# A change to a kernel

A Trainium2 kernel in Tile for eight cores. Each change is traced through the code before it is run; then its result is given, and at the end why.

## The inputs

From the reference program:

~~~python
kernel_name = 'mk_seq_preln_d1_jaxref_r4_321969'
~~~

The reference program's inputs, by name, type and shape, before any split over the cores:

~~~text
L0_attn_x: bfloat16 [1, 2048, 512]
L0_attn_Wq: bfloat16 [2048, 512]
L0_attn_Wk: bfloat16 [512, 512]
L0_attn_Wv: bfloat16 [512, 512]
L0_attn_Wo: bfloat16 [512, 2048]
L0_ffn_w_cls: bfloat16 [64, 512]
L0_ffn_bias: bfloat16 [64]
L0_ffn_w_gate_up: bfloat16 [32, 512, 512]
L0_ffn_w_down: bfloat16 [32, 256, 512]
~~~

## The kernel

This version passes the check below. Lines that stand in the diff are not repeated here, as marked.

~~~python
import numpy as np
import ml_dtypes
import concourse.bass as bass
from concourse import mybir
from concourse.kernels.custom_comms.mesh import (
    tile_mesh_allgather_device,
    tile_mesh_alltoall_device,
)
BF = mybir.dt.bfloat16
F32 = mybir.dt.float32
I32 = mybir.dt.int32
U32 = mybir.dt.uint32
AF = mybir.ActivationFunctionType
OP = mybir.AluOpType
AX = mybir.AxisListType
G8 = [list(range(8))]
KV = ("core_a", "core_b")
ALL = ("core_a", "core_b", "hbm")
S, D, HD = 2048, 512, 128
# ... lines 20 to 25 stand in the diff
        "L0_attn_Wk": (KV, None),
        "L0_attn_Wv": (KV, None),
        "L0_attn_Wo": (None, KV),
        "L0_ffn_w_gate_up": (ALL, None, None),
        "L0_ffn_w_down": (ALL, None, None),
    }
def bc(ap, axis, n):
    shape = list(ap.shape)
    shape[axis] = n
    return ap.broadcast_to(shape)
def _tables():
    inv = 1.0 / 10000.0 ** (np.arange(0, HD, 2, dtype=np.float32) / HD)
    t = np.arange(S, dtype=np.float32)
    fr = np.outer(t, inv).astype(np.float32)
    emb = np.concatenate([fr, fr], -1)
    cs = np.stack([np.cos(emb).T, np.sin(emb).T], 1)
    cs = cs.reshape(HD, 2, 2, HALF).transpose(2, 0, 1, 3)
    return np.ascontiguousarray(cs).astype(ml_dtypes.bfloat16)
def _consts():
    k = np.arange(128)
    ident = np.eye(128)
    rot = np.zeros((128, 128))
    for m in range(64):
        rot[m + 64, m] = -1.0
        rot[m, m + 64] = 1.0
# ... lines 51 to 74 stand in the diff
    hm_d = nc.inline_tensor(hm, name="half_tab")
    pid_s = SY.partition_id()
    pid_v = V.partition_id()
    with tc.tile_pool(name="sb", bufs=1) as sb, \
# ... lines 79 to 95 stand in the diff
        A.dma_start(out=wn[:, 2:6, :], in_=ins["L0_attn_Wq"][:, :].rearrange("(n p) d -> p n d", p=128))
        cs = sb.tile([128, 2, HALF], BF, name="cs")
        SY.dma_start(out=cs[:], in_=cs_d[bass.ds(pid_s % 2, 1)].rearrange("o d c t -> (o d) c t"))
        hm_t = sb.tile([128, 1], F32, name="hm_t")
        SY.dma_start(out=hm_t[:], in_=hm_d[bass.ds(pid_s, 1)].rearrange("o p f -> (o p) f"))
        won = sb.tile([128, 4, D], BF, name="won")
# ... lines 102 to 112 stand in the diff
        P.memset(zero[:], 0.0)
        acc = dr.tile([3072, D], BF, name="acc")
        accv = acc[:].rearrange("(n p) d -> p n d", p=128)
        for e in range(4):
            SY.dma_start(out=wgu[:, e], in_=ins["L0_ffn_w_gate_up"][e].rearrange("(k p) f -> p k f", p=128))
            SY.dma_start(out=wdn[:, e], in_=ins["L0_ffn_w_down"][e].rearrange("(k p) f -> p k f", p=128))
        for j in range(4):
            SY.dma_start(out=accv[:, j * 4:j * 4 + 4, :], in_=zero[:])
        ident = cst[:, 0:128]
        rot = cst[:, 128:256]
# ... lines 123 to 387 stand in the diff
                for f in range(2):
                    for k in range(4):
# ... lines 390 to 406 stand in the diff
        yr = sb.tile([128, 8, 2, D], BF, name="yr")
        tile_mesh_alltoall_device(
            tc, yr[:], acc[0:2048].rearrange("(n s p) d -> p s n d", n=2, s=8), "R p S n d -> S p R n d", replica_groups=G8)
        fin = sb.tile([128, 2, D], BF, name="fin")
        for hh in range(2):
            pf = bank()
            for r in range(8):
                T.matmul(pf[:], lhsT=ident, rhs=yr[:, r, hh, :], start=r == 0, stop=r == 7)
            V.tensor_tensor(fin[:, hh, :], pf[:], x1[:, hh, :], op=OP.add)
        fall = sb.tile([128, 8, 2, D], BF, name="fall")
        tile_mesh_allgather_device(tc, fall[:], fin[:], "R p n d -> S p R n d", replica_groups=G8)
        for hh, q in ((0, SY), (1, A)):
            q.dma_start(out=out[hh * HALF:(hh + 1) * HALF, :].rearrange("(r p) d -> p r d", p=128), in_=fall[:, :, hh, :])
~~~

## The check

Each version is built for the chip and then run in the instruction-level simulator with its race detector on. The run must end, and the outputs must be finite and agree with the reference within bounds. A version can fail by a data race, a semaphore race, a deadlock, NaN or inf, wrong values, a read of memory that it has not written, or a refusal by the build. The simulator fills memory that was never written with NaN and refuses most reads of bytes that still belong to an earlier tile. Tile gives a tile its slot at its first write; tiles of one tag take their slots in the order in which the code first writes them, while other ready work may be reordered; a deadlock over slots is found when the kernel is built.

## Change 1, to the kernel above

~~~diff
--- before.py
+++ after.py
@@ -20,6 +20,8 @@
 HALF = 1024
 NT = 8
 VE = 132
+XE = 544
+PE_ = 640
 def input_shard_spec():
     return {
         "L0_attn_Wq": (KV, None),
@@ -51,24 +53,27 @@
     caus = (k[None, :] >= k[:, None]).astype(np.float64)
     strict = (k[:, None] < k[None, :]).astype(np.float64)
     ones = np.ones((128, 128))
-    i32 = np.tile(np.arange(32)[None], (128, 1))
+    i32 = np.tile(np.repeat(np.arange(32), 4)[None], (128, 1))
     i8 = np.tile(np.arange(8)[None], (128, 1))
-    jj = np.tile(np.arange(16)[None], (128, 1))
-    c = np.concatenate([ident, rot, caus, strict, ones, i32, i8, jj], 1)
+    jj = np.tile(np.arange(16)[None] + 1, (128, 1))
+    pick = (k[:, None] // 4 == np.arange(32)[None]).astype(np.float64)
+    diag = np.tile((k[:, None] % 4 == np.arange(4)[None]).astype(np.float64), (1, 16))
+    c = np.concatenate([ident, rot, caus, strict, ones, i32, i8, jj, pick, diag], 1)
     return c.astype(ml_dtypes.bfloat16)
 def kernel(tc, ins, outs):
     nc = tc.nc
     V, A, P, T, SY = nc.vector, nc.scalar, nc.gpsimd, nc.tensor, nc.sync
     x = ins["L0_attn_x"][0]
     out = outs[0][0]
-    cst_d = nc.inline_tensor(_consts(), name="cst_tab")
+    cst_np = _consts()
+    cst_d = nc.inline_tensor(cst_np, name="cst_tab")
     cs_d = nc.inline_tensor(_tables(), name="rope_tab")
     f32c = np.zeros((128, 16), np.float32)
     f32c[:, 0] = np.arange(128)
     f32c[:, 1] = 1e-5
-    f32c[:, 2] = -0.5
+    f32c[:, 2] = 1e-6
     for c in range(8):
-        f32c[:, 8 + c] = 2048 + c * 128 + np.arange(128)
+        f32c[:, 8 + c] = 2048 + c * 128 + np.arange(128) + 128
     fc_d = nc.inline_tensor(f32c, name="f32_tab")
     hm = np.zeros((8, 128, 1), np.float32)
     hm[1::2] = 1.0
@@ -79,17 +84,21 @@
             tc.tile_pool(name="wk", bufs=2) as wk, \
             tc.tile_pool(name="dr", bufs=1, space=bass.MemoryType.DRAM) as dr, \
             tc.tile_pool(name="ps", bufs=1, space=bass.MemoryType.PSUM) as ps:
-        def bank(dtype=F32, tag="mm", bufs=3, shape=None):
-            n = 512 if dtype == F32 else 1024
-            return ps.tile(shape or [128, n], dtype, tag=tag, bufs=bufs, name=tag)
+        def bank(dtype=F32, shape=None):
+            if dtype == F32:
+                return ps.tile(shape or [128, 512], dtype, tag="mm", bufs=6, name="mm")
+            return ps.tile(shape or [128, 1024], dtype, tag="tr", bufs=2, name="tr")
+        def work(shape, dtype, name, bufs=3):
+            return wk.tile(shape, dtype, name=name, bufs=bufs)
+        A.preload_act_table_set("natural_log_exp_and_others")
         xt = sb.tile([128, NT, D], BF, name="xt")
         xh = x[bass.ds((pid_s % 2) * HALF, HALF), :].rearrange("(n p) d -> p n d", p=128)
-        cst = sb.tile([128, 5 * 128 + 56], BF, name="cst")
-        SY.dma_start(out=xt[:, 0:2, :], in_=xh[:, 0:2, :])
-        A.dma_start(out=cst[:], in_=cst_d[:, :])
-        SY.dma_start(out=xt[:, 2:8, :], in_=xh[:, 2:8, :])
+        cst = sb.tile([128, cst_np.shape[1]], BF, name="cst")
         fc = sb.tile([128, 16], F32, name="fc")
         A.dma_start(out=fc[:], in_=fc_d[:, :])
+        A.dma_start(out=cst[:], in_=cst_d[:, :])
+        for b in range(4):
+            SY.dma_start(out=xt[:, 2 * b:2 * b + 2, :], in_=xh[:, 2 * b:2 * b + 2, :])
         wn = sb.tile([128, 6, D], BF, name="wn")
         A.dma_start(out=wn[:, 0, :], in_=ins["L0_attn_Wk"][:, :])
         A.dma_start(out=wn[:, 1, :], in_=ins["L0_attn_Wv"][:, :])
@@ -102,11 +111,11 @@
         SY.dma_start(out=won[:], in_=ins["L0_attn_Wo"][:, :].rearrange("(n p) d -> p n d", p=128))
         wcn = sb.tile([64, D], BF, name="wcn")
         SY.dma_start(out=wcn[:], in_=ins["L0_ffn_w_cls"][:, :])
+        xo = sb.tile([128, 2, D], BF, name="xo")
+        for hh in range(2):
+            SY.dma_start(out=xo[:, hh, :], in_=x[bass.ds(pid_s * 128 + hh * HALF, 128), :])
         biasb = sb.tile([128, 64], BF, name="biasb")
         SY.dma_start(out=biasb[:], in_=bc(ins["L0_ffn_bias"][:].unsqueeze(0), 0, 128))
-        xo = sb.tile([128, 2, D], BF, name="xo")
-        for hh in range(2):
-            SY.dma_start(out=xo[:, hh, :], in_=x[bass.ds(pid_s * 128 + hh * HALF, 128), :])
         wgu = sb.tile([128, 4, 4, D], BF, name="wgu")
         wdn = sb.tile([128, 4, 2, D], BF, name="wdn")
         zero = sb.tile([128, 4, D], BF, name="zero")
@@ -123,265 +132,321 @@
         caus = cst[:, 256:384]
         strict = cst[:, 384:512]
         ones = cst[:, 512:640]
-        io32 = cst[:, 640:672]
-        io8 = cst[:, 672:680]
-        io16 = cst[:, 680:696]
-        identf = sb.tile([128, 128], F32, name="identf")
-        V.tensor_copy(identf[:], ident)
+        io32 = cst[:, 640:768]
+        io8 = cst[:, 768:776]
+        io16 = cst[:, 776:792]
+        pick = cst[:, 792:824]
+        diag = cst[:, 824:888].rearrange("p (c e) -> p c e", e=4)
         wT = sb.tile([128, 6, 4, 128], BF, name="wT")
-        for r in range(6):
-            pt = bank(BF, "tr", 2, [128, 4, 128])
+        def wtrans(r):
+            pt = bank(BF, [128, 4, 128])
             for k in range(4):
                 T.transpose(pt[:, k, :], wn[:, r, k * 128:(k + 1) * 128], ident)
             A.copy(wT[:, r], pt[:])
         xnT = sb.tile([128, 4, HALF], BF, name="xnT")
-        def rstd_of(mv, n, tag):
-            ve = wk.tile([128, n], F32, name="ve" + tag)
-            rs = wk.tile([128, n], F32, name="rs" + tag)
-            P.tensor_scalar(ve[:], mv[:, :, 1], 1e-5, None, op0=OP.add)
-            P.tensor_tensor(rs[:], ve[:], bc(fc[:, 2:3], 1, n), op=OP.pow)
-            return rs
-        for b in range(4):
-            st = wk.tile([128, 2, 6], F32, name="st")
-            mv = wk.tile([128, 2, 2], F32, name="mv")
+        def ln1(b):
+            st = work([128, 2, 6], F32, "st", 2)
+            mv = work([128, 2, 2], F32, "mv", 2)
             for i in range(2):
                 V.bn_stats(st[:, i, :], xt[:, 2 * b + i, :])
                 V.bn_aggr(mv[:, i, :], st[:, i, :])
-            rs = rstd_of(mv, 2, "1")
+            rs = work([128, 2], F32, "rs", 2)
+            lv = work([128, 2], F32, "lv", 2)
+            A.activation(lv[:], mv[:, :, 1], AF.Ln, bias=fc[:, 1:2])
+            A.activation(rs[:], lv[:], AF.Exp, scale=-0.5)
             for i in range(2):
                 t = 2 * b + i
-                xn = wk.tile([128, D], BF, name="xn")
+                xn = work([128, D], BF, "xn")
                 V.tensor_scalar(xn[:], xt[:, t, :], mv[:, i, 0:1], rs[:, i:i + 1], op0=OP.subtract, op1=OP.mult)
-                pt = bank(BF, "tr", 2, [128, 4, 128])
+                pt = bank(BF, [128, 4, 128])
                 for k in range(4):
                     T.transpose(pt[:, k, :], xn[:, k * 128:(k + 1) * 128], ident)
-                (V.tensor_copy if t % 2 == 0 else A.copy)(xnT[:, :, t * 128:(t + 1) * 128], pt[:])
+                A.copy(xnT[:, :, t * 128:(t + 1) * 128], pt[:])
         fT = sb.tile([128, 5, HALF], BF, name="fT")
         def proj(row, slot, hf):
             pq = bank()
             tok = slice(hf * 512, hf * 512 + 512)
             for k in range(4):
                 T.matmul(pq[:], lhsT=wT[:, row, k, :], rhs=xnT[:, k, tok], start=k == 0, stop=k == 3)
-            qb = wk.tile([128, 512], BF, name="qb")
+            qb = work([128, 512], BF, "qb")
             A.copy(qb[:], pq[:])
-            qc = wk.tile([128, 512], BF, name="qc")
-            qs = wk.tile([128, 512], BF, name="qs")
+            qc = work([128, 512], BF, "qc")
+            qs = work([128, 512], BF, "qs")
             V.tensor_tensor(qc[:], qb[:], cs[:, 0, tok], op=OP.mult)
             P.tensor_tensor(qs[:], qb[:], cs[:, 1, tok], op=OP.mult)
             pr = bank()
             T.matmul(pr[:], lhsT=ident, rhs=qc[:], start=True, stop=False)
             T.matmul(pr[:], lhsT=rot, rhs=qs[:], start=False, stop=True)
-            r = wk.tile([128, 512], BF, name="rr")
+            r = work([128, 512], BF, "rr")
             A.activation(r[:], pr[:], AF.Relu, scale=-1.0)
-            e = wk.tile([128, 512], BF, name="ee")
+            e = work([128, 512], BF, "ee")
             A.activation(e[:], r[:], AF.Exp, scale=-1.0)
             V.scalar_tensor_tensor(fT[:, slot, tok], pr[:], 1.0, e[:], op0=OP.add, op1=OP.max)
-        for hf in range(2):
-            proj(0, 0, hf)
         ve = sb.tile([128, NT, VE], BF, name="vext")
-        V.memset(ve[:, :, 128:VE], 1.0)
+        P.memset(ve[:, :, 128:VE], 1.0)
         kf = sb.tile([128, NT, 128], BF, name="kf")
-        for b in range(2):
+        pre = sb.tile([128, NT + 1, VE], F32, name="pre")
+        P.memset(pre[:, 0, :], 0.0)
+        def vproj(b):
             pv = bank(shape=[128, 4, 128])
             for i in range(4):
                 t = 4 * b + i
                 for k in range(4):
                     T.matmul(pv[:, i, :], lhsT=xnT[:, k, t * 128:(t + 1) * 128], rhs=wT[:, 1, k, :], start=k == 0, stop=k == 3)
             A.copy(ve[:, 4 * b:4 * b + 4, 0:128], pv[:])
-            pt = bank(BF, "tr", 2, [128, 4, 128])
+        def kstate(b):
+            pt = bank(BF, [128, 4, 128])
             for i in range(4):
                 t = 4 * b + i
                 T.transpose(pt[:, i, :], fT[:, 0, t * 128:(t + 1) * 128], ident)
             V.tensor_copy(kf[:, 4 * b:4 * b + 4, :], pt[:])
-        pre = sb.tile([128, NT + 1, VE], F32, name="pre")
-        V.memset(pre[:, 0, :], 0.0)
-        for c0 in range(0, NT, 3):
-            dl = bank(shape=[128, 3, VE])
-            for t in range(c0, min(c0 + 3, NT)):
-                T.matmul(dl[:, t - c0, :], lhsT=kf[:, t, :], rhs=ve[:, t, :], start=True, stop=True)
-                V.tensor_tensor(pre[:, t + 1, :], dl[:, t - c0, :], pre[:, t, :], op=OP.add)
+            for c0 in range(4 * b, 4 * b + 4, 2):
+                dl = bank(shape=[128, 2, VE])
+                for t in range(c0, c0 + 2):
+                    T.matmul(dl[:, t - c0, :], lhsT=kf[:, t, :], rhs=ve[:, t, :], start=True, stop=True)
+                for t in range(c0, c0 + 2):
+                    V.tensor_tensor(pre[:, t + 1, :], dl[:, t - c0, :], pre[:, t, :], op=OP.add)
+        wtrans(0)
+        ln1(0)
+        ln1(1)
+        wtrans(1)
+        proj(0, 0, 0)
+        ln1(2)
+        ln1(3)
+        vproj(0)
+        proj(0, 0, 1)
+        kstate(0)
+        vproj(1)
+        wtrans(2)
+        kstate(1)
         st_mine = sb.tile([128, VE], BF, name="st_mine")
         V.tensor_copy(st_mine[:], pre[:, NT, :])
         st_all = sb.tile([128, 8, VE], BF, name="st_all")
         tile_mesh_allgather_device(tc, st_all[:], st_mine[:], "R P F -> S P R F", replica_groups=G8)
         for h in range(4):
-            for hf in range(2):
-                proj(2 + h, 1 + h, hf)
+            if h:
+                wtrans(2 + h)
+            proj(2 + h, 1 + h, 0)
         woT = sb.tile([128, 4, D], BF, name="woT")
         for h in range(4):
-            pt = bank(BF, "tr", 2, [128, 4, 128])
+            pt = bank(BF, [128, 4, 128])
             for o in range(4):
                 T.transpose(pt[:, o, :], won[:, o, h * 128:(h + 1) * 128], ident)
             A.copy(woT[:, h, :].rearrange("p (o c) -> p o c", o=4), pt[:])
-        wcT = sb.tile([128, 4, 64], F32, name="wcT")
-        pt = bank(BF, "tr", 2, [128, 4, 64])
+        wcT = sb.tile([128, 4, 64], BF, name="wcT")
+        pt = bank(BF, [128, 4, 64])
         for k in range(4):
             T.transpose(pt[:, k, :], wcn[:, k * 128:(k + 1) * 128], ident[0:64, 0:64])
-        A.copy(wcT[:], pt[:])
+        V.tensor_copy(wcT[:], pt[:])
+        wwc = sb.tile([128, 4, 64], BF, name="wwc")
+        pw = bank(shape=[128, 5, 64])
+        for h in range(4):
+            for o in range(4):
+                T.matmul(pw[:, h, :], lhsT=won[:, o, h * 128:(h + 1) * 128], rhs=wcT[:, o, :], start=o == 0, stop=o == 3)
+        for k in range(4):
+            T.matmul(pw[:, 4, :], lhsT=ones, rhs=wcT[:, k, :], start=k == 0, stop=k == 3)
+        V.tensor_copy(wwc[:], pw[:, 0:4, :])
+        rwc = sb.tile([128, 64], F32, name="rwc")
+        V.tensor_copy(rwc[:], pw[:, 4, :])
         sinit = sb.tile([128, VE], BF, name="sinit")
         sview = st_all[:].rearrange("p (g h) f -> p g h f", h=2)
         V.tensor_scalar(sinit[:], sview[:, bass.ds(pid_v // 2, 1), 0, :].rearrange("p o f -> p (o f)"), hm_t[:], None, op0=OP.mult)
         scb = sb.tile([128, NT, VE], BF, name="scb")
-        V.tensor_tensor(scb[:], pre[:, 0:NT, :], bc(sinit[:].unsqueeze(1), 1, NT), op=OP.add)
-        part = sb.tile([128, NT, D], BF, name="part")
-        for c in range(NT):
+        for c in range(0, NT, 2):
+            V.tensor_tensor(scb[:, c:c + 2, :], pre[:, c:c + 2, :], bc(sinit[:].unsqueeze(1), 1, 2), op=OP.add)
+        part = sb.tile([128, NT, PE_], BF, name="part")
+        pms, ots = {}, {}
+        def score(c):
             tok = slice(c * 128, (c + 1) * 128)
-            sc = scb[:, c, :]
             pscore = bank(shape=[128, 4, 128])
             T.matmul(pscore[:], lhsT=fT[:, 0, tok], rhs=fT[:, 1:5, tok], start=True, stop=True)
-            pm = wk.tile([128, 4, 128], BF, name="pm")
-            V.tensor_tensor(pm[:], pscore[:], bc(caus.unsqueeze(1), 1, 4), op=OP.mult)
-            num = ps.tile([128, 4, 256], F32, tag="num", bufs=1, name="num")
+            pms[c] = work([128, 4, 128], BF, "pm")
+            V.tensor_tensor(pms[c][:], pscore[:], bc(caus.unsqueeze(1), 1, 4), op=OP.mult)
+        def attend(c):
+            tok = slice(c * 128, (c + 1) * 128)
+            den = bank(shape=[128, 4, 128])
+            num = bank(shape=[128, 4, 128])
+            T.matmul(den[:], lhsT=bc(scb[:, c, 128:129], 1, 128), rhs=fT[:, 1:5, tok], start=True, stop=False)
+            T.matmul(den[:], lhsT=ones, rhs=pms[c][:], start=False, stop=True)
+            T.matmul(num[:], lhsT=scb[:, c, 0:128], rhs=fT[:, 1:5, tok], start=True, stop=False)
+            T.matmul(num[:], lhsT=ve[:, c, 0:128], rhs=pms[c][:], start=False, stop=True)
+            lnd = work([128, 4, 128], F32, "lnd")
+            A.activation(lnd[:], den[:], AF.Ln, bias=fc[:, 2:3])
+            rec = work([128, 4, 128], F32, "rec")
+            A.activation(rec[:], lnd[:], AF.Exp, scale=-1.0)
+            ots[c] = work([128, 4, 128], BF, "oT")
+            V.tensor_tensor(ots[c][:], num[:], rec[:], op=OP.mult)
+        def outproj(c):
+            po = bank()
+            pl = ps.tile([128, 64], F32, tag="tr", bufs=2, name="pl")
             for h in range(4):
-                T.matmul(num[:, h, 0:129], lhsT=fT[:, 1 + h, tok], rhs=sc[:, 0:129], start=True, stop=False)
-                T.matmul(num[:, h, 0:129], lhsT=pm[:, h, :], rhs=ve[:, c, 0:129], start=False, stop=True)
-            den = wk.tile([128, 4], F32, name="den")
-            V.tensor_scalar(den[:], num[:, :, 128], 1e-6, None, op0=OP.add)
-            rec = wk.tile([128, 4], F32, name="rec")
-            V.reciprocal(rec[:], den[:])
-            ob = wk.tile([128, 4, 128], BF, name="ob")
-            V.tensor_tensor(ob[:], num[:, :, 0:128], bc(rec[:].unsqueeze(2), 2, 128), op=OP.mult)
-            pt = bank(BF, "tr", 2, [128, 4, 128])
-            for h in range(4):
-                T.transpose(pt[:, h, :], ob[:, h, :], ident)
-            oT = wk.tile([128, 4, 128], BF, name="oT")
-            A.copy(oT[:], pt[:])
-            po = bank()
-            for h in range(4):
-                T.matmul(po[:], lhsT=oT[:, h, :], rhs=woT[:, h, :], start=h == 0, stop=h == 3)
-            (V.tensor_copy if c % 2 == 0 else A.copy)(part[:, c, :], po[:])
-        got = sb.tile([128, 8, D], BF, name="got")
+                T.matmul(po[:], lhsT=ots[c][:, h, :], rhs=woT[:, h, :], start=h == 0, stop=h == 3)
+                T.matmul(pl[:], lhsT=ots[c][:, h, :], rhs=wwc[:, h, :], start=h == 0, stop=h == 3)
+            A.copy(part[:, c, 0:512], po[:])
+            V.tensor_copy(part[:, c, 512:640].bitcast(F32), pl[:])
+        score(0)
+        for c in range(NT):
+            if c < 4:
+                proj(2 + c, 1 + c, 1)
+            if c + 1 < NT:
+                score(c + 1)
+            attend(c)
+            if c:
+                outproj(c - 1)
+            if c == 5:
+                xoT = sb.tile([128, 2, 4, 128], BF, name="xoT")
+                px_ = bank(shape=[128, 2, 64])
+                for hh in range(2):
+                    pt = bank(BF, [128, 4, 128])
+                    for k in range(4):
+                        T.transpose(pt[:, k, :], xo[:, hh, k * 128:(k + 1) * 128], ident)
+                    A.copy(xoT[:, hh], pt[:])
+                    for k in range(4):
+                        T.matmul(px_[:, hh, :], lhsT=xoT[:, hh, k, :], rhs=wcT[:, k, :], start=k == 0, stop=k == 3)
+                xlog = sb.tile([128, 2, 64], F32, name="xlog")
+                V.tensor_copy(xlog[:], px_[:])
+        outproj(NT - 1)
+        it8 = sb.tile([128, 8, 64], BF, name="it8")
+        P.tensor_copy(it8[:], bc(io8.unsqueeze(2), 2, 64))
+        hit = sb.tile([128, 8, 16, 4], BF, name="hit")
+        for e in range(4):
+            P.tensor_copy(hit[:, :, :, e], bc(io16.unsqueeze(1), 1, 8))
+        got = sb.tile([128, 8, PE_], BF, name="got")
         tile_mesh_alltoall_device(tc, got[:], part[:], replica_groups=G8)
         gv = got[:].rearrange("p (g h) f -> p g h f", h=2)
+        lraw = sb.tile([128, 2, 64], F32, name="lraw")
+        lsum = sb.tile([128, 2, 64], F32, name="lsum")
+        V.tensor_reduce(lsum[:], gv[:, :, :, 512:640].bitcast(F32).rearrange("p g h e -> p h e g"), axis=AX.X, op=OP.add)
+        V.tensor_tensor(lraw[:], lsum[:], xlog[:], op=OP.add)
         x1 = sb.tile([128, 2, D], F32, name="x1")
-        xn2 = sb.tile([128, 2, D], BF, name="xn2")
-        st = wk.tile([128, 2, 6], F32, name="st")
-        mv = wk.tile([128, 2, 2], F32, name="mv")
+        st = wk.tile([128, 2, 6], F32, name="st2")
+        mv = wk.tile([128, 2, 2], F32, name="mv2")
+        rs = wk.tile([128, 2], F32, name="rs2")
+        nmr = wk.tile([128, 2], F32, name="nmr")
+        lc = sb.tile([128, 2, 64], F32, name="lc")
         for hh in range(2):
             px = bank()
             T.matmul(px[:], lhsT=ident, rhs=xo[:, hh, :], start=True, stop=False)
             for g in range(4):
-                T.matmul(px[:], lhsT=ident, rhs=gv[:, g, hh, :], start=False, stop=g == 3)
+                T.matmul(px[:], lhsT=ident, rhs=gv[:, g, hh, 0:512], start=False, stop=g == 3)
             V.bn_stats(st[:, hh, :], px[:])
             A.copy(x1[:, hh, :], px[:])
             V.bn_aggr(mv[:, hh, :], st[:, hh, :])
-        rs = rstd_of(mv, 2, "2")
-        xn2f = sb.tile([128, 2, D], F32, name="xn2f")
-        xn2T = sb.tile([128, 2, 4, 128], F32, name="xn2T")
-        plog = bank(shape=[128, 2, 64])
-        for hh in range(2):
-            V.tensor_scalar(xn2f[:, hh, :], x1[:, hh, :], mv[:, hh, 0:1], rs[:, hh:hh + 1], op0=OP.subtract, op1=OP.mult)
-            P.tensor_copy(xn2[:, hh, :], xn2f[:, hh, :])
-            pt = bank(shape=[128, 4, 128])
-            for k in range(4):
-                T.transpose(pt[:, k, :], xn2f[:, hh, k * 128:(k + 1) * 128], identf[:])
-            (V.tensor_copy if hh == 0 else A.copy)(xn2T[:, hh], pt[:])
-            for k in range(4):
-                T.matmul(plog[:, hh, :], lhsT=xn2T[:, hh, k, :], rhs=wcT[:, k, :], start=k == 0, stop=k == 3)
+            nm = wk.tile([128, 1], F32, name="nm")
+            V.tensor_scalar(nm[:], mv[:, hh, 0:1], -1.0, None, op0=OP.mult)
+            V.scalar_tensor_tensor(lc[:, hh, :], rwc[:], nm[:], lraw[:, hh, :], op0=OP.mult, op1=OP.add)
+        lnv = wk.tile([128, 2], F32, name="lnv")
+        A.activation(lnv[:], mv[:, :, 1], AF.Ln, bias=fc[:, 1:2])
+        A.activation(rs[:], lnv[:], AF.Exp, scale=-0.5)
         nmx = wk.tile([128, 2], F32, name="nmx")
-        V.tensor_reduce(nmx[:], plog[:], axis=AX.X, op=OP.max, negate=True)
-        sc_ = sb.tile([128, 2, 64], F32, name="sc_")
+        V.tensor_reduce(nmx[:], lc[:], axis=AX.X, op=OP.max, negate=True)
+        V.tensor_tensor(nmr[:], nmx[:], rs[:], op=OP.mult)
+        ex = sb.tile([128, 2, 64], F32, name="ex")
         ssum = wk.tile([128, 2], F32, name="ssum")
         for hh in range(2):
-            A.activation(sc_[:, hh, :], plog[:, hh, :], AF.Exp, bias=nmx[:, hh:hh + 1], accum_out=ssum[:, hh:hh + 1])
-        srec = wk.tile([128, 2], F32, name="srec")
-        V.reciprocal(srec[:], ssum[:])
-        V.tensor_tensor(sc_[:], sc_[:], bc(srec[:].unsqueeze(2), 2, 64), op=OP.mult)
+            A.activation(ex[:, hh, :], lc[:, hh, :], AF.Exp, scale=rs[:, hh:hh + 1], bias=nmr[:, hh:hh + 1], accum_out=ssum[:, hh:hh + 1])
         sel = sb.tile([128, 2, 64], F32, name="sel")
-        V.tensor_tensor(sel[:], sc_[:], bc(biasb[:].unsqueeze(1), 1, 2), op=OP.add)
         m8 = wk.tile([128, 2, 8], F32, name="m8")
         rep = sb.tile([128, 2, 64], F32, name="rep")
         for hh in range(2):
+            V.scalar_tensor_tensor(sel[:, hh, :], biasb[:], ssum[:, hh:hh + 1], ex[:, hh, :], op0=OP.mult, op1=OP.add)
             V.max(m8[:, hh, :], sel[:, hh, :])
             V.match_replace(rep[:, hh, :], m8[:, hh, :], sel[:, hh, :], -1e30)
+        msend = sb.tile([128, 8, 2, 4], BF, name="msend")
+        V.tensor_tensor(msend[:].rearrange("p s h e -> p h s e"), rep[:, :, 0:32].rearrange("p h (s e) -> p h s e", e=4),
+                        sel[:, :, 0:32].rearrange("p h (s e) -> p h s e", e=4), op=OP.not_equal)
+        mrecv = sb.tile([128, 8, 8], BF, name="mrecv")
+        tile_mesh_alltoall_device(tc, mrecv[:], msend[:].rearrange("p s h e -> p s (h e)"), replica_groups=G8)
         msk = sb.tile([128, 2, 64], F32, name="msk")
         V.tensor_tensor(msk[:], rep[:], sel[:], op=OP.not_equal)
         wsel = sb.tile([128, 2, 64], F32, name="wsel")
-        V.tensor_tensor(wsel[:], sc_[:], msk[:], op=OP.mult)
+        V.tensor_tensor(wsel[:], ex[:], msk[:], op=OP.mult)
         ws = wk.tile([128, 2, 2], F32, name="ws")
         V.tensor_reduce(ws[:], wsel[:].rearrange("p a (b c) -> p a b c", b=2), axis=AX.X, op=OP.add)
         wt_ = wk.tile([128, 2], F32, name="wt_")
         V.tensor_tensor(wt_[:], ws[:, :, 0], ws[:, :, 1], op=OP.add)
-        V.tensor_scalar(wt_[:], wt_[:], 1e-20, None, op0=OP.add)
+        V.scalar_tensor_tensor(wt_[:], ssum[:], 1e-20, wt_[:], op0=OP.mult, op1=OP.add)
         wr = wk.tile([128, 2], F32, name="wr")
         V.reciprocal(wr[:], wt_[:])
-        V.tensor_scalar(wr[:], wr[:], 1.5, None, op0=OP.mult)
         wz = wk.tile([128, 2], F32, name="wz")
         V.tensor_tensor(wz[:], ws[:, :, 1], wr[:], op=OP.mult)
+        V.tensor_scalar(wz[:], wz[:], 1.5 * 1.5, 1.5, op0=OP.mult, op1=OP.add)
         gsc = wk.tile([128, 2], F32, name="gsc")
-        V.scalar_tensor_tensor(gsc[:], wz[:], 1.0, wr[:], op0=OP.add, op1=OP.mult)
-        gt = sb.tile([128, 2, 32], F32, name="gt")
-        V.tensor_tensor(gt[:], wsel[:, :, 0:32], bc(gsc[:].unsqueeze(2), 2, 32), op=OP.mult)
-        gsend = sb.tile([128, 8, 2, 4], BF, name="gsend")
-        for hh in range(2):
-            V.scalar_tensor_tensor(
-                gsend[:, :, hh, :], gt[:, hh, :].rearrange("p (s e) -> p s e", e=4), 1e-30,
-                msk[:, hh, 0:32].rearrange("p (s e) -> p s e", e=4), op0=OP.max, op1=OP.mult)
-        grecv = sb.tile([128, 8, 8], BF, name="grecv")
-        tile_mesh_alltoall_device(tc, grecv[:], gsend[:].rearrange("p s h e -> p s (h e)"), replica_groups=G8)
-        xall = dr.tile([2, 8, 128, D], BF, name="xall")
+        V.tensor_tensor(gsc[:], wz[:], wr[:], op=OP.mult)
+        xn2 = sb.tile([128, 2, XE], BF, name="xn2")
+        V.tensor_tensor(xn2[:, :, 512:544], wsel[:, :, 0:32], bc(gsc[:].unsqueeze(2), 2, 32), op=OP.mult)
+        for hh in range(2):
+            V.tensor_scalar(xn2[:, hh, 0:512], x1[:, hh, :], mv[:, hh, 0:1], rs[:, hh:hh + 1], op0=OP.subtract, op1=OP.mult)
+        warm = wk.tile([128, 2], F32, name="warm")
+        A.activation(warm[:], ssum[:], AF.Silu)
+        xall = dr.tile([2, 8, 128, XE], BF, name="xall")
         tile_mesh_allgather_device(
             tc, xall[:].rearrange("n r p d -> p r n d"), xn2[:], "R p n d -> S p R n d", replica_groups=G8)
-        grj = grecv[:].rearrange("p r (h e) -> p h r e", h=2)
-        gj = sb.tile([128, 16, 4], BF, name="gj")
-        V.tensor_copy(gj[:].rearrange("p (h r) e -> p h r e", h=2), grj)
-        mj = sb.tile([128, 16, 4], BF, name="mj")
-        V.tensor_scalar(mj[:], gj[:], 0.0, None, op0=OP.is_gt)
+        grj = mrecv[:].rearrange("p r (h e) -> p h r e", h=2)
+        off = sb.tile([128, 16, 4], F32, name="off")
+        V.tensor_scalar(off[:].rearrange("p (h r) e -> p h r e", h=2), grj, -4096.0, 4096.0, op0=OP.mult, op1=OP.add)
         ppos = bank(shape=[128, 16, 4])
-        T.matmul(ppos[:], lhsT=strict, rhs=mj[:], start=True, stop=False)
+        T.matmul(ppos[:], lhsT=strict, rhs=grj, start=True, stop=False)
         for j in range(15):
-            T.matmul(ppos[:, j + 1:16, :], lhsT=ones, rhs=bc(mj[:, j, :].unsqueeze(1), 1, 15 - j), start=False, stop=j == 14)
-        off = sb.tile([128, 64], F32, name="off")
-        mjf = mj[:].rearrange("p j e -> p (j e)")
-        V.tensor_scalar(off[:], mjf, -4096.0, 4096.0, op0=OP.mult, op1=OP.add)
+            src = mrecv[:, j % 8, (j // 8) * 4:(j // 8) * 4 + 4]
+            T.matmul(ppos[:, j + 1:16, :], lhsT=ones, rhs=bc(src.unsqueeze(1), 1, 15 - j), start=False, stop=j == 14)
         posi = sb.tile([128, 64], I32, name="posi")
-        V.tensor_tensor(posi[:], ppos[:].rearrange("p j e -> p (j e)"), off[:], op=OP.add)
+        V.tensor_tensor(posi[:], ppos[:].rearrange("p j e -> p (j e)"), off[:].rearrange("p j e -> p (j e)"), op=OP.add)
         ai = sb.tile([128, 64], I32, name="ai")
         bi = sb.tile([128, 64], I32, name="bi")
-        V.tensor_scalar(ai[:], posi[:], 3, None, op0=OP.arith_shift_right)
-        V.tensor_scalar(bi[:], posi[:], 7, None, op0=OP.bitwise_and)
+        V.tensor_scalar(bi[:], posi[:], 5, None, op0=OP.arith_shift_right)
+        V.tensor_scalar(ai[:], posi[:], 31, None, op0=OP.bitwise_and)
         ab = sb.tile([128, 64], BF, name="ab")
         bb = sb.tile([128, 64], BF, name="bb")
+        V.tensor_copy(bb[:], bi[:])
         V.tensor_copy(ab[:], ai[:])
-        V.tensor_copy(bb[:], bi[:])
-        A1 = sb.tile([128, 64, 32], BF, name="A1")
-        B1 = sb.tile([128, 64, 4, 8], BF, name="B1")
-        V.tensor_tensor(B1[:, :, 3, :], bc(bb[:].unsqueeze(2), 2, 8), bc(io8.unsqueeze(1), 1, 64), op=OP.is_equal)
-        V.tensor_scalar(B1[:, :, 1, :], B1[:, :, 3, :], fc[:, 0:1], None, op0=OP.mult)
-        V.tensor_tensor(B1[:, :, 2, :], B1[:, :, 3, :], bc(gj[:].rearrange("p j e -> p (j e)").unsqueeze(2), 2, 8), op=OP.mult)
-        hi64 = sb.tile([128, 16, 4], BF, name="hi64")
-        V.tensor_copy(hi64[:], bc(io16.unsqueeze(2), 2, 4))
-        V.tensor_tensor(B1[:, :, 0, :], B1[:, :, 3, :], bc(hi64[:].rearrange("p j e -> p (j e)").unsqueeze(2), 2, 8), op=OP.mult)
-        V.tensor_tensor(A1[:], bc(ab[:].unsqueeze(2), 2, 32), bc(io32.unsqueeze(1), 1, 64), op=OP.is_equal)
-        psl = bank(shape=[128, 4, 4, 8])
+        oh = sb.tile([128, 8, 64], BF, name="oh")
+        B1 = sb.tile([128, 2, 8, 64], BF, name="B1")
+        A1 = sb.tile([128, 16, 32, 4], BF, name="A1")
+        V.tensor_tensor(oh[:], bc(bb[:].unsqueeze(1), 1, 8), it8[:], op=OP.is_equal)
+        V.tensor_tensor(B1[:, 0], oh[:], hit[:].rearrange("p b j e -> p b (j e)"), op=OP.mult)
+        V.tensor_scalar(B1[:, 1], oh[:], fc[:, 0:1], None, op0=OP.mult)
+        abj = ab[:].rearrange("p (j e) -> p j e", e=4)
+        for j0 in range(0, 16, 4):
+            V.tensor_tensor(A1[:, j0:j0 + 4], bc(abj[:, j0:j0 + 4, :].unsqueeze(2), 2, 32),
+                            bc(io32.rearrange("p (a e) -> p a e", e=4).unsqueeze(1), 1, 4), op=OP.is_equal)
+        psl = bank(shape=[128, 16, 4])
         for j in range(16):
-            T.matmul(psl[:], lhsT=A1[:, 4 * j:4 * j + 4, :], rhs=B1[:, 4 * j:4 * j + 4], start=j == 0, stop=j == 15)
-        sl = sb.tile([128, 4, 2, 4], F32, name="sl")
+            T.matmul(psl[:], lhsT=A1[:, j].rearrange("p a e -> p (a e)"), rhs=B1[:, :, :, 4 * j:4 * j + 4].rearrange("p v b e -> p (v b) e"),
+                     start=j == 0, stop=j == 15)
+        slm = sb.tile([128, 2, 2, 4, 4], BF, name="slm")
+        V.tensor_tensor(slm[:].rearrange("p v h q e -> p (v h q) e"), psl[:], diag, op=OP.mult)
+        pslot = bank(shape=[128, 2, 2, 4])
+        for q in range(4):
+            T.matmul(pslot[32 * q:32 * q + 32], lhsT=pick, rhs=slm[:, :, :, q, :], start=True, stop=True)
+        sl = sb.tile([128, 2, 8], F32, name="sl")
+        V.tensor_copy(sl[:], pslot[:].rearrange("p v h e -> p v (h e)"))
+        tokf = sb.tile([128, 8], F32, name="tokf")
+        V.scalar_tensor_tensor(tokf[:], sl[:, 0, :], 128.0, sl[:, 1, :], op0=OP.mult, op1=OP.add)
+        gidx = sb.tile([128, 8], U32, name="gidx")
+        V.tensor_scalar(gidx[:], tokf[:], -128.0, 0.0, op0=OP.add, op1=OP.max)
+        unu = sb.tile([128, 8], F32, name="unu")
+        V.scalar_tensor_tensor(unu[:], tokf[:], 64.0, fc[:, 8:16], op0=OP.is_lt, op1=OP.mult)
+        sidx = sb.tile([128, 8], U32, name="sidx")
+        V.scalar_tensor_tensor(sidx[:], tokf[:], -128.0, unu[:], op0=OP.add, op1=OP.add)
+        xflat = xall[:].rearrange("n r p d -> (n r p) d")
+        xgs = {}
         for e in range(4):
-            for bq in range(4):
-                src = psl[32 * e:32 * e + 32, e].rearrange("p v (h b) -> p h v b", h=2)[:, :, :, bq]
-                (V.tensor_copy if bq % 2 == 0 else A.copy)(sl[32 * bq:32 * bq + 32, e], src)
-        tokf = sb.tile([128, 8], F32, name="tokf")
-        slv = sl[:].rearrange("p e h v -> p (e h) v")
-        V.scalar_tensor_tensor(tokf[:], slv[:, :, 0], 128.0, slv[:, :, 1], op0=OP.mult, op1=OP.add)
-        gidx = sb.tile([128, 8], U32, name="gidx")
-        V.tensor_copy(gidx[:], tokf[:])
-        unu = sb.tile([128, 8], F32, name="unu")
-        V.tensor_scalar(unu[:], slv[:, :, 3], -1.0, 1.0, op0=OP.mult, op1=OP.add)
-        V.tensor_tensor(unu[:], unu[:], fc[:, 8:16], op=OP.mult)
-        sidx = sb.tile([128, 8], U32, name="sidx")
-        V.tensor_tensor(sidx[:], tokf[:], unu[:], op=OP.add)
-        xflat = xall[:].rearrange("n r p d -> (n r p) d")
+            for hh in range(2):
+                xg = wk.tile([128, XE], BF, name="xg", bufs=8)
+                i = 4 * hh + e
+                P.indirect_dma_start(out=xg[:], out_offset=None, in_=xflat, in_offset=bass.IndirectOffsetOnAxis(ap=gidx[:, i:i + 1], axis=0))
+                xgs[e, hh] = xg
         for e in range(4):
-            xgT = wk.tile([128, 4, 256], BF, name="xgT")
+            xgT = work([128, 4, 256], BF, "xgT")
+            sg_ = work([128, 2], F32, "sgate")
             for hh in range(2):
-                xg = wk.tile([128, D], BF, name="xg", bufs=4)
-                i = 2 * e + hh
-                P.indirect_dma_start(out=xg[:], out_offset=None, in_=xflat, in_offset=bass.IndirectOffsetOnAxis(ap=gidx[:, i:i + 1], axis=0))
-                pt = bank(BF, "tr", 2, [128, 4, 128])
+                xg = xgs[e, hh]
+                pt = bank(BF, [128, 4, 128])
                 for k in range(4):
                     T.transpose(pt[:, k, :], xg[:, k * 128:(k + 1) * 128], ident)
                 V.tensor_copy(xgT[:, :, hh * 128:hh * 128 + 128], pt[:])
+                V.tensor_copy(sg_[:, hh:hh + 1], xg[:, bass.ds(pid_v * 4 + (512 + e), 1)])
             pgu = []
             for gu in range(2):
                 pg = bank(shape=[128, 2, 256])
@@ -390,17 +455,17 @@
                         c0 = gu * 256 + f * 128
                         T.matmul(pg[:, f, :], lhsT=wgu[:, e, k, c0:c0 + 128], rhs=xgT[:, k, :], start=k == 0, stop=k == 3)
                 pgu.append(pg)
-            sg = wk.tile([128, 2, 256], BF, name="sg")
+            sg = work([128, 2, 256], BF, "sg")
             A.activation(sg[:], pgu[0][:], AF.Silu)
-            act = wk.tile([128, 2, 256], BF, name="act")
+            act = work([128, 2, 256], BF, "act")
             V.tensor_tensor(act[:], pgu[1][:], sg[:], op=OP.mult)
             for hh in range(2):
-                i = 2 * e + hh
+                i = 4 * hh + e
                 py = bank()
                 for f in range(2):
                     T.matmul(py[:], lhsT=act[:, f, hh * 128:hh * 128 + 128], rhs=wdn[:, e, f, :], start=f == 0, stop=f == 1)
-                yb = wk.tile([128, D], BF, name="yb")
-                A.activation(yb[:], py[:], AF.Copy, scale=sl[:, e, hh, 2:3])
+                yb = work([128, D], BF, "yb", 4)
+                A.activation(yb[:], py[:], AF.Copy, scale=sg_[:, hh:hh + 1])
                 P.indirect_dma_start(
                     out=acc[:], out_offset=bass.IndirectOffsetOnAxis(ap=sidx[:, i:i + 1], axis=0),
                     in_=yb[:], in_offset=None, compute_op=OP.add)
~~~

### Trace

1. Hunks in order.
   - Constants: `XE`, `PE_`; the table becomes 888 columns; `f32c` columns 2 and 8 to 15 change.
   - Pools: PSUM `mm` 6 and `tr` 2; `work()` gives `wk` tags three buffers by default; activation-table preload; load order.
   - LN1, projections and k-state become functions; rstd uses Ln/Exp; new `wwc`, `rwc`.
   - Attention computes transposed `num` and `den`; new `lnd`, wider `rec`; `part`/`got` rows are 640 wide; new `pl`, `xoT`, `xlog`.
   - Router: logits from `lraw`; `msend`/`mrecv` carry masks; gates ride in `xn2` columns 512:544.
   - Slots: new `it8`, `hit`, `oh`, `slm`, `pslot`; `A1` and `B1` change shape.
   - Experts: `xg` has 8 buffers, `sgate` is new, `yb` has 4 buffers.

2. Constant offsets. 5·128 = 640, then 128, 8, 16, 32 and 64 give 768, 776, 792, 824 and 888. The slices end at `cst[:, 824:888]`, and the tile takes `cst_np.shape[1]` = 888. The offsets agree.

3. PSUM. Six `mm` plus two `tr` is eight banks. `pl` is 256 bytes in a `tr` slot. In `attend`, `den` is first written before `num`; in c = 5, `px_` is first written after a `tr` tile. One pass of the loop first writes at most one each of `pscore`, `den`, `num`, `po`, and `px_` in c = 5 or `pq` and `pr` for c < 4, which six slots hold. Nothing cycles.

4. Is `fT` complete before each score? `score(0)` to `score(3)` read the first half, written by `proj(2 + h, 1 + h, 0)`. At c = 3 the code runs `proj(5, 4, 1)` and then `score(4)`; slots 1 to 4 have their second halves by then. At c = 7 no further score is issued, and `outproj(NT - 1)` closes the last chunk. `wtrans(2)` precedes the collective, and rows 3 to 5 come in the loop.

5. Attention algebra. `den` sums `scb[:, c, 128:129]` broadcast over 128 columns against q, then ones against `pms[c]`, so every partition holds the denominator. `num` is value dimension by head and token, which `outproj` takes as lhsT. The exponent of minus Ln(den + 1e-6) is the reciprocal.

6. Packed logits. `part[:, c, 512:640].bitcast(F32)` starts at byte 1280c + 1024, a multiple of 4, with 64 floats. The exchange moves those bytes as bf16; low halves may look like bf16 NaN, but the arithmetic reader bitcasts back to F32. Whether the simulator objects to such a pattern in a copy is not shown.

7. Router scale. `ex` is unnormalised, and `sel` = bias·ssum + ex keeps the ordering. The gate is (1.5 + 2.25·ws1/wt)/wt, equal to the old (1 + 1.5·ws1/wt)·1.5/wt once the common factor cancels.

8. Slots. Position = 32·b + a, b = 4h + q. Mask 0 adds 4096, so b is at least 128 and matches none of 0 to 7. `pick` sums the four `e` rows of each a and writes quadrant q. A used slot gives 128(j+1) + p, and 128 is subtracted. An empty slot gives gather row 0 and scatter row 2048 + 128i + p, at most 3071 of 3072. Rows from 2048 are not read by `acc[0:2048]`.

9. `T.matmul(ppos[:], lhsT=strict, rhs=grj, ...)` pairs output [128,16,4] with rhs [128,2,8,4]. Both have 64 columns in the same order. Whether the builder wants equal ranks is not shown.

10. Does SBUF still hold? Bytes per partition, `sb` pool, one buffer per name.
   - Inputs: xt 8192, cst 1776, fc 64, wn 6144, cs 4096, hm_t 32, won 4096, wcn 1024, xo 2048, biasb 128, wgu 16384, wdn 8192, zero 4096: 56272.
   - Attention: wT 6144, xnT 8192, fT 10240, vext 2112, kf 2048, pre 4752, st_mine 264, st_all 2112, woT 4096, wcT 512, wwc 512, rwc 256, sinit 264, scb 2112, part 10240, xoT 2048, xlog 512: 56416.
   - Router: it8 1024, hit 1024, got 10240, lraw and lsum 1024, x1 4096, lc, ex, sel, rep, msk, wsel 3072, masks 256, xn2 2176: 22912.
   - Slots: off to bb 1280, oh 1024, B1 2048, A1 4096, slm and indices about 320: 8768.
   - Tail: yr 16384, fin 2048, fall 16384: 34816.
   The sum is 179184.

11. `wk` pool. xn 3072; qb, qc, qs, rr, ee 15360; pm 3072; lnd and rec 12288 (2048 each, three buffers); oT 3072; xg 8·1088 = 8704; xgT 6144; sg and act 6144; yb 4096; small tiles about 1700. That is about 63650, and the total is about 242800 bytes, or 237 KiB.

12. Is that count sound against the passing code? The same count before: `sb` swaps about 19300 of new bytes for 18600 (identf, xn2f, xn2T, old A1, B1 and others), about 178480. The old `wk`, two buffers, is 28672 plus xg 4096 plus about 1200. The total is near 212450, just below about 208 KiB. The Trainium skill's SBUF page gives 224 KiB active and about 208 KiB usable after the descriptor scratch. The new total passes even 224 KiB (229376) by over 13000 bytes.

13. Could slots be shared? Here, without `offset=`, tiles share only under one tag; the names differ, both pools stay open together to the end, and no `sb` tile is retired into another tag's slot in the printed lines. The growth comes from `bufs=3`, `lnd`, `rec`, eight `xg`, and wider `part` and `got`. No line removes an equal amount.

14. Weighing. The dataflow, slot order and indices close. Steps 6 and 9 are possible objections only. The space excess is met first, at build time, on every schedule. The forecast is a refusal for lack of SBUF space.

Verdict before the run: the build refuses it (chance of passing: 17 in 100).

### Result

The version was refused by the build.

~~~text
ValueError: Not enough space for pool "wk" with 61.96875 kb per partition, max_allocated=0 in MemoryType.SB. There was 32.78125 kb per partition left
Pool allocated at kernel.py:100
~~~

## Trying a fix

Steps 10 to 12 found this fault. The message's 61.96875 KiB is pool "wk" (step 11's count, 63456 bytes), and 32.78125 KiB is what "sb" leaves. The repair must free 29.1875 KiB, 29888 bytes; tiles of separate phases can share tags.

~~~diff
--- before.py
+++ after.py
@@ -89,6 +89,6 @@
                 return ps.tile(shape or [128, 512], dtype, tag="mm", bufs=6, name="mm")
             return ps.tile(shape or [128, 1024], dtype, tag="tr", bufs=2, name="tr")
-        def work(shape, dtype, name, bufs=3):
-            return wk.tile(shape, dtype, name=name, bufs=bufs)
+        def work(shape, dtype, name, bufs=3, tag=None):
+            return wk.tile(shape, dtype, name=name, tag=tag or name, bufs=bufs)
         A.preload_act_table_set("natural_log_exp_and_others")
         xt = sb.tile([128, NT, D], BF, name="xt")
@@ -157,5 +157,5 @@
             for i in range(2):
                 t = 2 * b + i
-                xn = work([128, D], BF, "xn")
+                xn = work([128, D], BF, "xn", tag="pm")
                 V.tensor_scalar(xn[:], xt[:, t, :], mv[:, i, 0:1], rs[:, i:i + 1], op0=OP.subtract, op1=OP.mult)
                 pt = bank(BF, [128, 4, 128])
@@ -273,8 +273,7 @@
             lnd = work([128, 4, 128], F32, "lnd")
             A.activation(lnd[:], den[:], AF.Ln, bias=fc[:, 2:3])
-            rec = work([128, 4, 128], F32, "rec")
-            A.activation(rec[:], lnd[:], AF.Exp, scale=-1.0)
+            A.activation(lnd[:], lnd[:], AF.Exp, scale=-1.0)
             ots[c] = work([128, 4, 128], BF, "oT")
-            V.tensor_tensor(ots[c][:], num[:], rec[:], op=OP.mult)
+            V.tensor_tensor(ots[c][:], num[:], lnd[:], op=OP.mult)
         def outproj(c):
             po = bank()
@@ -319,5 +318,5 @@
         V.tensor_reduce(lsum[:], gv[:, :, :, 512:640].bitcast(F32).rearrange("p g h e -> p h e g"), axis=AX.X, op=OP.add)
         V.tensor_tensor(lraw[:], lsum[:], xlog[:], op=OP.add)
-        x1 = sb.tile([128, 2, D], F32, name="x1")
+        x1 = sb.tile([128, 2, D], F32, name="x1", tag="won")
         st = wk.tile([128, 2, 6], F32, name="st2")
         mv = wk.tile([128, 2, 2], F32, name="mv2")
@@ -403,5 +402,5 @@
         oh = sb.tile([128, 8, 64], BF, name="oh")
         B1 = sb.tile([128, 2, 8, 64], BF, name="B1")
-        A1 = sb.tile([128, 16, 32, 4], BF, name="A1")
+        A1 = sb.tile([128, 16, 32, 4], BF, name="A1", tag="woT")
         V.tensor_tensor(oh[:], bc(bb[:].unsqueeze(1), 1, 8), it8[:], op=OP.is_equal)
         V.tensor_tensor(B1[:, 0], oh[:], hit[:].rearrange("p b j e -> p b (j e)"), op=OP.mult)
@@ -439,5 +438,5 @@
                 xgs[e, hh] = xg
         for e in range(4):
-            xgT = work([128, 4, 256], BF, "xgT")
+            xgT = work([128, 4, 256], BF, "xgT", tag="lnd")
             sg_ = work([128, 2], F32, "sgate")
             for hh in range(2):
@@ -456,7 +455,7 @@
                         T.matmul(pg[:, f, :], lhsT=wgu[:, e, k, c0:c0 + 128], rhs=xgT[:, k, :], start=k == 0, stop=k == 3)
                 pgu.append(pg)
-            sg = work([128, 2, 256], BF, "sg")
+            sg = work([128, 2, 256], BF, "sg", tag="qb")
             A.activation(sg[:], pgu[0][:], AF.Silu)
-            act = work([128, 2, 256], BF, "act")
+            act = work([128, 2, 256], BF, "act", tag="qc")
             V.tensor_tensor(act[:], pgu[1][:], sg[:], op=OP.mult)
             for hh in range(2):
@@ -465,5 +464,5 @@
                 for f in range(2):
                     T.matmul(py[:], lhsT=act[:, f, hh * 128:hh * 128 + 128], rhs=wdn[:, e, f, :], start=f == 0, stop=f == 1)
-                yb = work([128, D], BF, "yb", 4)
+                yb = work([128, D], BF, "yb", tag="qs")
                 A.activation(yb[:], py[:], AF.Copy, scale=sg_[:, hh:hh + 1])
                 P.indirect_dma_start(
~~~

In "wk", xn saves 3072 bytes, rec 6144, xgT 6144, sg and act 6144, yb 4096: 25600, leaving 36.96875 KiB. In "sb", x1 and A1 save 8192, so 40.78125 KiB is left for it. Each shared tag's earlier tiles are read out before the later phase needs them, so no slot cycle is expected. The main risk is a second fault that the refusal hid, such as the rank mismatch of step 9. Chance of passing: 64 in 100.

The patched version produced NaN or inf.

~~~text
concourse.bass_interp.WorkerFailure: Worker process crashed during simulation: 1 (exit code 1), 7 (exit code 1)
Worker 1 raised bass_rust.NonfiniteError: part_557 has 39 nan elements, 0.047607421875%
(The other workers' errors are in this exception's `raised`, and on stderr.)
~~~

### A second try, on top of the first

The first fault is gone: the version builds and runs, and another fault now shows, the one step 6 left open. The 39 NaN elements are 0.047607421875% of 81920 = 128·640, the bf16 elements of one destination's block of `part`. Columns 512:640 of it hold 64 F32 logits per partition. Each low half is 16 mantissa bits, which read as bf16 are NaN about once in 256: about 32 in 8192. The exchange reads `part` as bf16. The repair can let it read F32 elements. With `part` and `got` declared F32 at 320 columns, the logits are true floats and each pair of finite bf16 values is a finite float, its exponent being the upper value's. Viewing only the arguments as F32 would also do, but leaves the remote destination as a view of another dtype.

~~~diff
--- before.py
+++ after.py
@@ -22,5 +22,5 @@
 VE = 132
 XE = 544
-PE_ = 640
+PE_ = 320
 def input_shard_spec():
     return {
@@ -255,5 +255,5 @@
         for c in range(0, NT, 2):
             V.tensor_tensor(scb[:, c:c + 2, :], pre[:, c:c + 2, :], bc(sinit[:].unsqueeze(1), 1, 2), op=OP.add)
-        part = sb.tile([128, NT, PE_], BF, name="part")
+        part = sb.tile([128, NT, PE_], F32, name="part")
         pms, ots = {}, {}
         def score(c):
@@ -282,6 +282,6 @@
                 T.matmul(po[:], lhsT=ots[c][:, h, :], rhs=woT[:, h, :], start=h == 0, stop=h == 3)
                 T.matmul(pl[:], lhsT=ots[c][:, h, :], rhs=wwc[:, h, :], start=h == 0, stop=h == 3)
-            A.copy(part[:, c, 0:512], po[:])
-            V.tensor_copy(part[:, c, 512:640].bitcast(F32), pl[:])
+            A.copy(part[:, c, 0:256].bitcast(BF), po[:])
+            V.tensor_copy(part[:, c, 256:320], pl[:])
         score(0)
         for c in range(NT):
@@ -311,10 +311,10 @@
         for e in range(4):
             P.tensor_copy(hit[:, :, :, e], bc(io16.unsqueeze(1), 1, 8))
-        got = sb.tile([128, 8, PE_], BF, name="got")
+        got = sb.tile([128, 8, PE_], F32, name="got")
         tile_mesh_alltoall_device(tc, got[:], part[:], replica_groups=G8)
         gv = got[:].rearrange("p (g h) f -> p g h f", h=2)
         lraw = sb.tile([128, 2, 64], F32, name="lraw")
         lsum = sb.tile([128, 2, 64], F32, name="lsum")
-        V.tensor_reduce(lsum[:], gv[:, :, :, 512:640].bitcast(F32).rearrange("p g h e -> p h e g"), axis=AX.X, op=OP.add)
+        V.tensor_reduce(lsum[:], gv[:, :, :, 256:320].rearrange("p g h e -> p h e g"), axis=AX.X, op=OP.add)
         V.tensor_tensor(lraw[:], lsum[:], xlog[:], op=OP.add)
         x1 = sb.tile([128, 2, D], F32, name="x1", tag="won")
@@ -328,5 +328,5 @@
             T.matmul(px[:], lhsT=ident, rhs=xo[:, hh, :], start=True, stop=False)
             for g in range(4):
-                T.matmul(px[:], lhsT=ident, rhs=gv[:, g, hh, 0:512], start=False, stop=g == 3)
+                T.matmul(px[:], lhsT=ident, rhs=gv[:, g, hh, 0:256].bitcast(BF), start=False, stop=g == 3)
             V.bn_stats(st[:, hh, :], px[:])
             A.copy(x1[:, hh, :], px[:])
~~~

Rows stay 1280 bytes, so the space totals and the logits' byte offset 1024 are unchanged. Every element the exchange now reads is a finite float, and the bf16 readers see the same bytes as before. The new risks are `bitcast(BF)` on an F32 slice, which must double the last dimension to 512, and an exchange of F32 elements. The router and expert phases have not run yet and may hold another fault. Chance of passing: 73 in 100.

The patched version passed the check.

The run confirms both patches together, also that the builder takes `bitcast(BF)` on an F32 slice; the patched version was not run on a chip. The shared tags, together with dropping `rec`, cure the space fault, giving up `yb`'s fourth buffer and some freedom between phases. The F32 declarations move the same bytes as before, so that part only quiets the check. That F32 views as arguments would also do is untested, and what they mean for the remote destination is a guess.

## Why change 1 failed

The rule that decides the build is in its message: a pool must fit in the bytes per partition that the pools before it leave. Before the change "wk" took about 33984 bytes, mostly with two buffers a tag, and that protected these lines; "sb" grew by only about 700.

The second fault has its own rule, borne out by the second run: the simulator judges the elements that a copy reads by the dtype of the view, so F32 bytes read as bf16 can count as NaN although no arithmetic uses them so. Before the change `part` held true bf16 values only.

On a chip. The build refuses this version, so no program exists and nothing reaches a chip.

The trace in hindsight. The forecast of a refusal was right. Steps 10 to 12 decided it, by adding both pools and testing the method on the passing kernel, whose recount of about 212460 fits under about 208 KiB.

One figure is false: step 11's "small tiles about 1700", with its "about 63650"; the true values are 1504 and 63456. The first try's "step 11's count, 63456 bytes" is therefore the message's figure, not the step's. Step 1 is also loose in saying that projections become functions: `proj` was one before; the V projection becomes one, as `vproj`, and the output projection, as `outproj`. Step 10's 179184 recounts from its list but leaves out padding, of which the code shows 80 bytes.

Step 6's doubt proved to be a real second fault for the check, hidden by the refusal, so step 14 rated it too low with "possible objections only". Step 9's doubt is settled the other way: the patched version keeps that matmul and passes, so the ranks may differ. Step 3's reading of the PSUM slots also held, as the patches leave those tiles alone.

To carry over. When a change raises the default buffer count of a work pool and adds fp32 tiles in a kernel already close to 208 KiB, add up both SBUF pools in bytes. Run the same sum on the passing version to test the count. When it also packs floats into a bf16 tile, ask what every copy of that tile reads: the simulator can take the low halves for NaN.
